# A change to a kernel

A Trainium2 kernel in Tile for eight cores. Each change is traced through the code before it is run; then its result is given, and at the end why.

## The kernel

This version passes the check below. Lines that stand in the diff are not repeated here, as marked.

~~~python
import contextlib
import ml_dtypes
import numpy as np
import concourse.bass as bass
import concourse.tile as tile
from concourse import mybir
F32 = mybir.dt.float32
I32 = mybir.dt.int32
BF = mybir.dt.bfloat16
ALU = mybir.AluOpType
ACTF = mybir.ActivationFunctionType
# ... lines 12 to 17 stand in the diff
EPS = 1e-5
TINY = -1e-30
NC_ = 6
QC = 4 * S
LAST = S - 160
TN = [128] * 5 + [4 * LAST]
NG = 6
def input_shard_spec():
    return {}
def _consts():
    p = np.arange(128)
    s = p % 32
    t32 = np.tile(np.arange(32), 4)
    t19 = np.tile(np.arange(LAST), 4)
    hi = np.zeros((128, D))
    hi[np.arange(64), 128 + np.arange(64)] = 1
    hi[64 + np.arange(64), np.arange(64)] = 1
    mask = np.zeros((128, 204))
    mask[:, :128] = np.where(t32[None, :] > s[:, None], DECAY ** t32[None, :], 0.0)
    mask[:, 128:] = np.where(t19[None, :] > s[:, None], DECAY ** t19[None, :], 0.0)
    j = np.arange(256)
    thr = [np.where(j[None, :] < (128 * t + p)[:, None], TINY, 0.0) for t in range(2)]
    hb = [("eye", np.eye(128)), ("thr0", thr[0]), ("thr1", thr[1]),
          ("iota", np.broadcast_to(np.arange(D)[None, :], (128, D)))]
    h2 = [("ihi", hi), ("d32", np.broadcast_to(DECAY ** t32[None, :], (128, 128))),
          ("d19", np.broadcast_to(DECAY ** t19[None, :], (128, 4 * LAST)))]
    f = [("mask", mask), ("cg", np.stack([DECAY ** (-(32.0 * c + s) - 1.0) for c in range(NC_)], 1))]
    out = []
    for group, dt in ((hb, ml_dtypes.bfloat16), (h2, ml_dtypes.bfloat16), (f, np.float32)):
        off, cols = {}, 0
        for name, a in group:
            off[name] = (cols, cols + a.shape[1])
            cols += a.shape[1]
        out.append((np.concatenate([a for _, a in group], 1).astype(dt), off))
    code = np.ascontiguousarray(np.broadcast_to((15 - np.arange(E, dtype=np.int32))[None, :], (128, E)))
    return out, code
def kernel(tc: tile.TileContext, ins: dict, outs: list) -> None:
    nc = tc.nc
    V = nc.vector
    A = nc.scalar
    G = nc.gpsimd
    T = nc.tensor
    out = outs[0][:, :, :]
    ins = {k: v[tuple(slice(None) for _ in v.shape)] for k, v in ins.items()}
    x = ins["x"]
    ((c1, o1), (c2, o2), (c3, o3)), code = _consts()
    c1_d = nc.inline_tensor(c1, name="c1_d")
    c2_d = nc.inline_tensor(c2, name="c2_d")
    c3_d = nc.inline_tensor(c3, name="c3_d")
    code_d = nc.inline_tensor(code, name="code_d")
    wt_d = nc.dram_tensor("wt_d", [NG, E, 256], BF)
    with contextlib.ExitStack() as es:
        P1 = es.enter_context(tc.sbuf_pool(name="p1", bufs=1))
        W2 = es.enter_context(tc.sbuf_pool(name="w2", bufs=2))
        W3 = es.enter_context(tc.sbuf_pool(name="w3", bufs=3))
        W4 = es.enter_context(tc.sbuf_pool(name="w4", bufs=4))
        PS = es.enter_context(tc.psum_pool(name="ps", bufs=1))
        def ps(tag, bufs, shape=(128, 512), dt=F32):
            return PS.tile(list(shape), dt, tag=tag, bufs=bufs, name=tag)
        def misc(shape=(128, 512), dt=F32):
            return ps("misc", 2, shape, dt)
        def ubank(shape=(128, 512), dt=F32):
            return ps("u", 2, shape, dt)
        def gbank(shape=(128, 512), dt=F32):
            return ps("g", 2, shape, dt)
        def ybank(shape=(128, 2, D), dt=F32):
            return ps("y", 2, shape, dt)
        x0 = P1.tile([128, 1, 2, 2 * D], BF, name="x0")
        xs = P1.tile([128, NB, 2, 2 * D], BF, name="xs")
        k1 = P1.tile([128, c1.shape[1]], BF, name="k1")
        k2 = P1.tile([128, c2.shape[1]], BF, name="k2")
        k3 = P1.tile([128, c3.shape[1]], F32, name="k3")
        cod = P1.tile([128, E], I32, name="cod")
        C1 = lambda n: k1[:, o1[n][0]:o1[n][1]]
        C2 = lambda n: k2[:, o2[n][0]:o2[n][1]]
        C3 = lambda n: k3[:, o3[n][0]:o3[n][1]]
        eye = C1("eye")
        gb_ = P1.tile([128, 3, D], BF, name="gb_")
        tb = P1.tile([128, 1], BF, name="tb")
        wk = P1.tile([128, 4, D], BF, name="wk")
        wv = P1.tile([128, 4, D], BF, name="wv")
        wq = P1.tile([128, 4, D], BF, name="wq")
        wo = P1.tile([128, 2, 512], BF, name="wo")
        wgr = P1.tile([8, 256], BF, name="wgr")
        NE = E + 1
        wul = P1.tile([128, NE, HID], BF, name="wul")
        wgl = P1.tile([128, NE, HID], BF, name="wgl")
        whi = P1.tile([128, NE, HID], BF, name="whi")
        wd = P1.tile([128, NE, D], BF, name="wd")
        brow = P1.tile([64, HID], BF, name="brow")
        bdt = P1.tile([128, D], BF, name="bdt")
        gwl = P1.tile([128, 2, E], BF, name="gwl")
        gbb = P1.tile([128, 2, E], BF, name="gbb")
        pid = nc.sync.partition_id()
        q = nc.sync
        dmy = P1.tile([128, 1], F32, name="dmy")
        V.memset(dmy[:], 0.0)
        A.activation(out=dmy[:], in_=dmy[:], func=ACTF.Silu)
        def bcast(nm, n=D):
            return ins[nm].unsqueeze(0).to_broadcast([128, n])
        def load_x(b):
            q.dma_start(out=xs[:, b:b + 2, :, D:2 * D].rearrange("p b t d -> p (b t) d"),
                        in_=x[bass.ds(pid * NB + b, 2)].rearrange("b (t p) d -> p (b t) d", t=2))
        q.dma_start(out=x0[:, 0, :, D:2 * D], in_=x[0].rearrange("(t p) d -> p t d", t=2))
        q.dma_start(out=gb_[:, 0], in_=bcast("L0_tok_gamma"))
        q.dma_start(out=gb_[:, 1], in_=bcast("L0_tok_w"))
        q.dma_start(out=k1[:], in_=c1_d[:, :])
        q.dma_start(out=wk[:], in_=ins["L0_attn_w_key"].rearrange("(a p) d -> p a d", p=128))
        q.dma_start(out=wv[:], in_=ins["L0_attn_w_value"].rearrange("(a p) d -> p a d", p=128))
        load_x(0)
        load_x(2)
        q.dma_start(out=wq[:], in_=ins["L0_attn_w_query"].rearrange("(a p) d -> p a d", p=128))
        q.dma_start(out=wo[:, 0], in_=ins["L0_attn_w_out"][0:128])
        q.dma_start(out=wo[0:64, 1], in_=ins["L0_attn_w_out"][128:192])
        load_x(4)
        load_x(6)
        g = nc.gpsimd
        G.memset(wgr[:], 0.0)
# ... lines 136 to 159 stand in the diff
        q.dma_start(out=whi[64:128, E], in_=ins["L0_ffn_sWg"][128:192])
        q.dma_start(out=wd[:, E], in_=ins["L0_ffn_sWd"][:, :])
        for e0, e1 in ((0, 3), (3, E)):
            q.dma_start(out=wul[:, e0:e1], in_=ins["L0_ffn_Wu"][e0:e1, 0:128].rearrange("e d h -> d e h"))
            q.dma_start(out=wgl[:, e0:e1], in_=ins["L0_ffn_Wg"][e0:e1, 0:128].rearrange("e d h -> d e h"))
            q.dma_start(out=whi[0:64, e0:e1], in_=ins["L0_ffn_Wu"][e0:e1, 128:192].rearrange("e d h -> d e h"))
            q.dma_start(out=whi[64:128, e0:e1], in_=ins["L0_ffn_Wg"][e0:e1, 128:192].rearrange("e d h -> d e h"))
            q.dma_start(out=wd[:, e0:e1], in_=ins["L0_ffn_Wd"][e0:e1].rearrange("e h d -> h e d"))
        gw = P1.tile([128, D], F32, name="gw")
# ... lines 169 to 194 stand in the diff
                    V.bn_stats(out=st[:, i], in_=xpart(xt, b0 + b, t))
                    V.bn_aggr(out=mv[:, i], in_=st[:, i])
# ... lines 197 to 227 stand in the diff
                T.transpose(t_[0:64, 1, a * 128:(a + 1) * 128], w[:, a, 128:192], eye)
# ... lines 229 to 234 stand in the diff
        T.transpose(wgT[:, 8:16], wgr[:, 128:256], eye[0:8, 0:8])
# ... lines 236 to 241 stand in the diff
            for a in range(2):
                aa = a2 * 2 + a
# ... lines 244 to 290 stand in the diff
                    h = hb * 4 + h4
                    r0 = 64 * (h % 2)
                    for i, (l, r) in enumerate([(kT0, wq), (vT0, woT)]):
                        T.matmul(kv[32 * h4:32 * h4 + 32, i * D:(i + 1) * D],
                                 lhsT=l[r0:r0 + 64, h // 2, 32 * c:32 * c + 32], rhs=r[r0:r0 + 64, h // 2],
# ... lines 296 to 301 stand in the diff
                    T.transpose(kt[:, hb, blk], Kg[:, c, hb, 128 * blk:128 * blk + 128], eye)
            A.activation(out=KT[:, c], in_=kt[:], func=ACTF.Copy, scale=float(DECAY ** (32 * c)))
            if c < NC_ - 1:
                for blk in range(2):
                    for hb in range(2):
# ... lines 307 to 312 stand in the diff
            xD = P1.tile([128, 2, QC], BF, name="xD%d" % qd)
            xTs[qd], xDs[qd] = xT, xD
            for k in range(3):
                pa = banks[0]()
# ... lines 317 to 323 stand in the diff
                if k < 2:
                    G.tensor_tensor(out=xD[:, k, 0:512].rearrange("p (c s) -> p c s", c=4),
                                    in0=xT[:, k, 0:512].rearrange("p (c s) -> p c s", c=4),
                                    in1=C2("d32").unsqueeze(1).to_broadcast([128, 4, 128]), op=ALU.mult)
                yield
                pb = banks[1]((128, QC - 512))
# ... lines 330 to 336 stand in the diff
                    G.tensor_tensor(out=xD[:, k, 512:640], in0=xT[:, k, 512:640], in1=C2("d32"), op=ALU.mult)
                    G.tensor_tensor(out=xD[:, k, 640:QC], in0=xT[:, k, 640:QC], in1=C2("d19"), op=ALU.mult)
                yield
        grp = {}
        def front(gi):
            qd, g3 = divmod(gi, 3)
            xT, xD = xTs[qd], xDs[qd]
            ns = [TN[2 * g3], TN[2 * g3 + 1]]
            last = ns[1] != 128
            h1 = W4.tile([128, 2, D], F32, name="h1")
            xtT = W4.tile([128, 2, 256], BF, name="xtT")
            wbf = W2.tile([128, 2, 128], BF, name="wbf")
            mv2 = W2.tile([128, 2, 2], F32, name="mv2")
            st2 = W2.tile([128, 2, 6], F32, name="st2")
            rst = W2.tile([128, 2], F32, name="rst")
            xt = W2.tile([128, 2, 256], BF, name="xt")
            G.memset(wbf[:], 0.0)
            G.memset(wbf[:, :, 16:17], 1.0)
            sp = misc((128, 2, 2, 128))
            for j in range(2):
                c = 2 * g3 + j
                for hb in range(2):
                    for blk in range(2):
                        T.matmul(sp[:, j, hb, 0:ns[j]], lhsT=KT[:, c, hb, blk], rhs=xT[:, blk, c * 128:c * 128 + ns[j]],
                                 start=(j == 0 and hb == 0 and blk == 0), stop=(blk == 1), skip_group_check=True)
            sT = W2.tile([128, 2, 2, 128], BF, name="sT")
            mk = C3("mask")
            if not last:
                V.tensor_tensor(out=sT[:].rearrange("p j h n -> p (j h) n"), in0=sp[:].rearrange("p j h n -> p (j h) n"),
                                in1=mk[:, 0:128].unsqueeze(1).to_broadcast([128, 4, 128]), op=ALU.mult)
            else:
                V.tensor_tensor(out=sT[:, 0], in0=sp[:, 0], in1=mk[:, 0:128].unsqueeze(1).to_broadcast([128, 2, 128]),
                                op=ALU.mult)
# ... lines 370 to 376 stand in the diff
                cs = slice(c * 128, c * 128 + n)
                o = hp[0:n, j]
                mm = [(hp[0:n, j, 0:128], xT[:, 0, cs], eye), (hp[0:n, j, 128:192], xT[:, 1, cs], C2("ihi")[:, 128:192]),
                      (hp[0:n, j, 0:64], xT[:, 1, cs], C2("ihi")[:, 0:64]), (hp[0:n, j, 64:192], xT[:, 2, cs], eye)]
                mm = [(hp[0:n, j], xT[:, 1, cs], C2("ihi")), mm[0], mm[3]]
                if c > 0:
                    mm += [(o, xD[:, blk, cs], Mb[:, c, blk]) for blk in range(2)]
                mm += [(o, sT[:, j, hb, 0:n], Vp[:, c, hb]) for hb in range(2)]
                for i, (o_, l, r) in enumerate(mm):
                    T.matmul(o_, lhsT=l, rhs=r, start=(i == 0 and j == 0), stop=(i == len(mm) - 1), skip_group_check=True)
            if last:
                V.memset(mv2[:], 1.0)
                G.memset(h1[:, 1], 0.0)
            for j in range(2):
                V.bn_stats(out=st2[0:ns[j], j], in_=hp[0:ns[j], j])
                V.bn_aggr(out=mv2[0:ns[j], j], in_=st2[0:ns[j], j])
            if last:
                A.copy(h1[:, 0], hp[:, 0])
                A.copy(h1[0:ns[1], 1], hp[0:ns[1], 1])
            else:
                A.copy(h1[:], hp[:])
            V.tensor_scalar(out=rst[:], in0=mv2[:, :, 1], scalar1=EPS, scalar2=None, op0=ALU.add)
            G.tensor_tensor(out=rst[:], in0=rst[:], in1=mhalf[:], op=ALU.pow)
            nm2 = W2.tile([128, 2], F32, name="nm2")
            V.scalar_tensor_tensor(out=nm2[:], in0=mv2[:, :, 0], scalar=-1.0, in1=rst[:], op0=ALU.mult, op1=ALU.mult)
            for j in range(2):
                A.activation(out=xt[:, j, 0:D], in_=h1[:, j], func=ACTF.Identity, scale=rst[:, j:j + 1],
# ... lines 404 to 417 stand in the diff
                for blk in range(2):
                    T.matmul(lgp[:, j], lhsT=xtT[:, blk, j * 128:(j + 1) * 128], rhs=gwl[:, blk],
                             start=(j == 0 and blk == 0), stop=(blk == 1), skip_group_check=True)
            lg = W2.tile([128, 2, E], F32, name="lg")
            bc = lambda a: a.unsqueeze(2).to_broadcast([128, 2, E])
            row = lambda a: a.unsqueeze(1).to_broadcast([128, 2, E])
            V.tensor_tensor(out=lg[:], in0=lgp[:], in1=row(gbb[:, 0]), op=ALU.add)
            r3 = W2.tile([128, 2], F32, name="r3")
            V.tensor_reduce(out=r3[:], in_=lg[:], axis=AX.X, op=ALU.max)
            V.tensor_tensor(out=lg[:], in0=lg[:], in1=bc(r3[:]), op=ALU.subtract)
            th = W2.tile([128, 2, E], F32, name="th")
            A.activation(out=th[:], in_=lg[:], func=ACTF.Tanh, scale=0.5)
            V.tensor_scalar(out=lg[:], in0=th[:], scalar1=-1.0, scalar2=1.0, op0=ALU.mult, op1=ALU.add)
            V.reciprocal(lg[:], lg[:])
            pr = W2.tile([128, 2, E], F32, name="pr")
            V.scalar_tensor_tensor(out=pr[:], in0=th[:], scalar=1.0, in1=lg[:], op0=ALU.add, op1=ALU.mult)
            V.tensor_reduce(out=r3[:], in_=pr[:], axis=AX.X, op=ALU.add)
            V.reciprocal(r3[:], r3[:])
            V.tensor_tensor(out=pr[:], in0=pr[:], in1=bc(r3[:]), op=ALU.mult)
            s_ = W2.tile([128, 2, E], F32, name="s_")
            V.tensor_tensor(out=s_[:], in0=pr[:], in1=row(bpos[:]), op=ALU.add)
            gs = W2.tile([128, 2, 8], F32, name="gs")
            s2 = s_[:].rearrange("p t (g k) -> p t g k", k=2)
            V.tensor_tensor(out=gs[:], in0=s2[:, :, :, 0], in1=s2[:, :, :, 1], op=ALU.add)
            crow = lambda n: cod[:, 16 - n:16].unsqueeze(1).to_broadcast([128, 2, n])
            V.scalar_tensor_tensor(out=gs[:].bitcast(I32), in0=gs[:].bitcast(I32), scalar=-16, in1=crow(8),
                                   op0=ALU.bitwise_and, op1=ALU.bitwise_or)
            V.scalar_tensor_tensor(out=s_[:].bitcast(I32), in0=s_[:].bitcast(I32), scalar=-16, in1=crow(16),
                                   op0=ALU.bitwise_and, op1=ALU.bitwise_or)
            m8 = W2.tile([128, 2, 8], F32, name="m8")
            for j in range(2):
                V.max(out=m8[:, j], in_=gs[:, j])
            V.tensor_tensor(out=gs[:], in0=gs[:], in1=m8[:, :, 3:4].to_broadcast([128, 2, 8]), op=ALU.is_ge)
            V.tensor_tensor(out=s2, in0=s2, in1=gs[:].unsqueeze(3).to_broadcast([128, 2, 8, 2]), op=ALU.mult)
            n8 = W2.tile([128, 2, 8], F32, name="n8")
            for j in range(2):
                V.max(out=n8[:, j], in_=s_[:, j])
# ... lines 455 to 474 stand in the diff
        PAIRS = [(E, 0)] + [(e, e + 1) for e in range(1, 15, 2)] + [(15,)]
        def up(gi, pair):
            d = grp[gi]
            xtT = d["xtT"]
            gn = sum(d["ns"])
            U = ubank((128, 2, 256))
            Gt = gbank((128, 2, 256))
            for i, e in enumerate(pair):
                T.matmul(U[:, i, 0:gn], lhsT=wul[:, e], rhs=xtT[:, 0, 0:gn], start=(i == 0), stop=False,
                         skip_group_check=True)
                T.matmul(Gt[:, i, 0:gn], lhsT=wgl[:, e], rhs=xtT[:, 0, 0:gn], start=(i == 0), stop=False,
                         skip_group_check=True)
            for i, e in enumerate(pair):
                T.matmul(U[:, i, 0:gn], lhsT=whi[0:64, e], rhs=xtT[0:64, 1, 0:gn], start=False, stop=True,
                         skip_group_check=True)
                T.matmul(Gt[:, i, 0:gn], lhsT=whi[64:128, e], rhs=xtT[64:128, 1, 0:gn], start=False, stop=True,
                         skip_group_check=True)
            su = W3.tile([128, 2, 256], BF, name="su")
            act = W3.tile([128, 2, 256], BF, name="act")
            for i, e in enumerate(pair):
                A.activation(out=su[:, i, 0:gn], in_=U[:, i, 0:gn], func=ACTF.Silu, bias=bias[:, e:e + 1])
            for i, e in enumerate(pair):
# ... lines 497 to 502 stand in the diff
                res = [(E, act[:, 0]), (0, aw[:, 1])]
            else:
                k = len(pair)
                G.tensor_tensor(out=aw[:, 0:k, 0:gn], in0=act[:, 0:k, 0:gn], in1=d["wb"][:, pair[0]:pair[0] + k, 0:gn],
                                op=ALU.mult)
                res = [(e, aw[:, i]) for i, e in enumerate(pair)]
            return res
        def down(gi, first, res, final):
            d = grp[gi]
            ns = d["ns"]
            if first:
                d["y"] = ybank()
                for j in range(2):
                    T.matmul(d["y"][0:ns[j], j], lhsT=d["wT"][:, j * 128:j * 128 + ns[j]], rhs=bdt[:], start=(j == 0),
                             stop=False, skip_group_check=True)
            y = d["y"]
            for e, a in res:
                for j in range(2):
                    T.matmul(y[0:ns[j], j], lhsT=a[:, j * 128:j * 128 + ns[j]], rhs=wd[:, e], start=False,
                             stop=final, skip_group_check=True)
            if final:
                yo = W2.tile([128, 2, D], BF, name="yo")
                if d["last"]:
                    G.memset(yo[:, 1], 0.0)
                    for j in range(2):
                        V.tensor_tensor(out=yo[0:ns[j], j], in0=y[0:ns[j], j], in1=d["h1"][0:ns[j], j], op=ALU.add)
                else:
                    V.tensor_tensor(out=yo[:], in0=y[:], in1=d["h1"][:], op=ALU.add)
                ev = evs[gi]
                inc = cc.remote_dma_broadcast_einops(ev[:], yo[:].rearrange("p a d -> p (a d)"), remote_sem=cc.sems[gi],
                                                     repeat="R p f -> S p R f")
                cc.wait_inc(cc.sems[gi], inc or 16, acquire=[ev[:]])
        def store(gi):
            if gi < NG - 1:
                for _ in range(5):
                    yield
            ns, ev = grp[gi]["ns"], evs[gi]
            qd, g3 = divmod(gi, 3)
            for j in range(2):
                c = 2 * g3 + j
                n4 = ns[j] // 4
                for b4 in range(4):
                    nc.sync.dma_start(
                        out=out.rearrange("(r w) s d -> s w r d", r=8)[32 * c:32 * c + n4, qd * 4 + b4],
# ... lines 547 to 583 stand in the diff
~~~

## The check

Each version is built for the chip and then run in the instruction-level simulator with its race detector on. The run must end, and the outputs must be finite and agree with the reference within bounds. A version can fail by a data race, a semaphore race, a deadlock, NaN or inf, wrong values, a read of memory that it has not written, or a refusal by the build. The simulator fills memory that was never written with NaN and refuses most reads of bytes that still belong to an earlier tile. Tile gives a tile its slot at its first write; tiles of one tag take their slots in the order in which the code first writes them, while other ready work may be reordered; a deadlock over slots is found when the kernel is built.

## Change 1, to the kernel above

~~~diff
--- before.py
+++ after.py
@@ -12,6 +12,8 @@
 AX = mybir.AxisListType
 PE = mybir.EngineType.PE
 SP = mybir.EngineType.SP
+DVE = mybir.EngineType.DVE
+ACT = mybir.EngineType.Activation
 NB, D, S = 8, 192, 179
 NH, E, HID = 8, 16, 128
 DECAY = 0.95
@@ -136,24 +138,24 @@
         g.dma_start(out=gb_[:, 2], in_=bcast("L0_tok_beta"))
         g.dma_start(out=tb[:], in_=bcast("L0_tok_b", 1))
         g.dma_start(out=wgr[:, 0:D], in_=ins["L0_attn_w_gate"][:, :])
-        g.dma_start(out=k3[:], in_=c3_d[:, :])
-        g.dma_start(out=k2[:], in_=c2_d[:, :])
         mhalf = P1.tile([128, 2], F32, name="mhalf")
-        V.memset(mhalf[:], -0.5)
-        V.memset(bdt[:], 0.0)
-        V.memset(gwl[:], 0.0)
-        V.memset(brow[:], 0.0)
+        G.memset(mhalf[:], -0.5)
+        G.memset(bdt[:], 0.0)
+        G.memset(gwl[:], 0.0)
+        G.memset(brow[:], 0.0)
+        q.dma_start(out=k3[:], in_=c3_d[:, :])
+        q.dma_start(out=k2[:], in_=c2_d[:, :])
         q.dma_start(out=gwl[:, 0], in_=ins["L0_ffn_gate_w"][0:128])
         q.dma_start(out=gwl[0:64, 1], in_=ins["L0_ffn_gate_w"][128:192])
         q.dma_start(out=gbb[:, 0], in_=bcast("L0_ffn_gate_b", E))
         q.dma_start(out=gbb[:, 1], in_=bcast("L0_ffn_bias", E))
         q.dma_start(out=cod[:], in_=code_d[:, :])
-        g.dma_start(out=brow[0:16], in_=ins["L0_ffn_bu"][:, :])
-        g.dma_start(out=brow[16:17], in_=ins["L0_ffn_sbu"].unsqueeze(0))
-        g.dma_start(out=brow[32:48], in_=ins["L0_ffn_bg"][:, :])
-        g.dma_start(out=brow[48:49], in_=ins["L0_ffn_sbg"].unsqueeze(0))
-        g.dma_start(out=bdt[0:16], in_=ins["L0_ffn_bd"][:, :])
-        g.dma_start(out=bdt[16:17], in_=ins["L0_ffn_sbd"].unsqueeze(0))
+        q.dma_start(out=brow[0:16], in_=ins["L0_ffn_bu"][:, :])
+        q.dma_start(out=brow[16:17], in_=ins["L0_ffn_sbu"].unsqueeze(0))
+        q.dma_start(out=brow[32:48], in_=ins["L0_ffn_bg"][:, :])
+        q.dma_start(out=brow[48:49], in_=ins["L0_ffn_sbg"].unsqueeze(0))
+        q.dma_start(out=bdt[0:16], in_=ins["L0_ffn_bd"][:, :])
+        q.dma_start(out=bdt[16:17], in_=ins["L0_ffn_sbd"].unsqueeze(0))
         q.dma_start(out=wul[:, E], in_=ins["L0_ffn_sWu"][0:128])
         q.dma_start(out=wgl[:, E], in_=ins["L0_ffn_sWg"][0:128])
         q.dma_start(out=whi[0:64, E], in_=ins["L0_ffn_sWu"][128:192])
@@ -169,26 +171,23 @@
         cst = P1.tile([128, 1], F32, name="cst")
         junk0 = P1.tile([128, D], F32, name="junk0")
         eyef = P1.tile([128, 128], F32, name="eyef")
-        V.tensor_tensor(out=gw[:], in0=gb_[:, 0], in1=gb_[:, 1], op=ALU.mult)
-        V.scalar_tensor_tensor(out=junk0[:], in0=gb_[:, 2], scalar=1.0, in1=gb_[:, 1], op0=ALU.mult, op1=ALU.mult,
-                               accum_out=cst[:])
-        V.tensor_tensor(out=cst[:], in0=cst[:], in1=tb[:], op=ALU.add)
-        V.tensor_copy(eyef[:], eye)
         def lnpart(xt, b, t):
             return xt[:, b, t, 0:D]
         def xpart(xt, b, t):
             return xt[:, b, t, D:2 * D]
         def blk3(xt, b, t, k):
             return xt[:, b, t, 128 * k:128 * k + 128]
-        def stats(xt, b0, nb, nm, pool_oh):
+        def stats(xt, b0, nb, nm, oh_eng):
             n2 = nb * 2
             st = P1.tile([128, n2, 6], F32, name=nm + "st")
             mv = P1.tile([128, n2, 2], F32, name=nm + "mv")
             dc = P1.tile([128, n2], F32, name=nm + "dc")
             rs = P1.tile([128, n2], F32, name=nm + "rs")
+            nmr = P1.tile([128, n2], F32, name=nm + "nmr")
             sc = P1.tile([128, n2], F32, name=nm + "sc")
             rk = P1.tile([128, n2], F32, name=nm + "rk")
             oh = P1.tile([128, nb, 2, D], BF, name=nm + "oh")
+            ohs[nm] = oh
             for b in range(nb):
                 for t in range(2):
                     i = b * 2 + t
@@ -197,31 +196,57 @@
                     j = W2.tile([128, D], BF, name="junk")
                     V.scalar_tensor_tensor(out=j[:], in0=xpart(xt, b0 + b, t), scalar=mv[:, i, 0:1], in1=gw[:],
                                            op0=ALU.subtract, op1=ALU.mult, accum_out=dc[:, i:i + 1])
-            V.tensor_scalar(out=rs[:], in0=mv[:, :, 1], scalar1=EPS, scalar2=None, op0=ALU.add)
-            G.tensor_tensor(out=rs[:], in0=rs[:], in1=mhalf[:, 0:1].to_broadcast([128, n2]), op=ALU.pow)
-            nmr = P1.tile([128, n2], F32, name=nm + "nmr")
-            V.scalar_tensor_tensor(out=nmr[:], in0=mv[:, :, 0], scalar=-1.0, in1=rs[:], op0=ALU.mult, op1=ALU.mult)
+                    if i == n2 - 1:
+                        V.tensor_scalar(out=rs[:], in0=mv[:, :, 1], scalar1=EPS, scalar2=None, op0=ALU.add)
+                        G.tensor_tensor(out=rs[:], in0=rs[:], in1=mhalf[:, 0:1].to_broadcast([128, n2]), op=ALU.pow)
+                    yield
             V.tensor_tensor(out=sc[:], in0=dc[:], in1=rs[:], op=ALU.mult)
             V.tensor_scalar(out=sc[:], in0=sc[:], scalar1=cst[:], scalar2=None, op0=ALU.add)
-            for b in range(nb):
+            V.scalar_tensor_tensor(out=nmr[:], in0=mv[:, :, 0], scalar=-1.0, in1=rs[:], op0=ALU.mult, op1=ALU.mult)
+            def spread(b):
                 sb = (ubank if b % 2 else gbank)((128, 256))
                 for t in range(2):
                     i = b * 2 + t
                     T.matmul(sb[:, t * 128:(t + 1) * 128], lhsT=sc[:, i:i + 1].to_broadcast([128, 128]),
                              rhs=eyef[:], start=(t == 0), stop=True, skip_group_check=True)
+                    A.activation(out=lnpart(xt, b0 + b, t), in_=xpart(xt, b0 + b, t), func=ACTF.Identity,
+                                 scale=rs[:, i:i + 1], bias=nmr[:, i:i + 1])
+                return sb
+            sb = spread(0)
+            yield
+            for b in range(nb):
+                nx = spread(b + 1) if b + 1 < nb else None
                 for t in range(2):
                     i = b * 2 + t
-                    A.activation(out=lnpart(xt, b0 + b, t), in_=xpart(xt, b0 + b, t), func=ACTF.Identity,
-                                 scale=rs[:, i:i + 1], bias=nmr[:, i:i + 1])
                     j = W2.tile([128, 256], BF, name="junk2")
                     V.scalar_tensor_tensor(out=j[:], in0=sb[:], scalar=sc[:, i:i + 1], in1=C1("thr%d" % t),
                                            op0=ALU.subtract, op1=ALU.is_gt, accum_out=rk[:, i:i + 1])
-                    (G if pool_oh else V).tensor_scalar(out=oh[:, b, t], in0=C1("iota"), scalar1=rk[:, i:i + 1],
-                                                        scalar2=None, op0=ALU.is_equal)
-            return oh
-        oh0 = stats(x0, 0, 1, "z", False)
+                    oh_eng.tensor_scalar(out=oh[:, b, t], in0=C1("iota"), scalar1=rk[:, i:i + 1],
+                                         scalar2=None, op0=ALU.is_equal)
+                sb = nx
+                yield
+        ohs = {}
+        order = es.enter_context(contextlib.ExitStack())
+        order.enter_context(tc.manual_schedule(engines={PE, DVE, ACT, SP}))
+        wz = P1.tile([128, 256], BF, name="wz")
+        G.memset(wz[:], 0.0)
+        def warm(n):
+            t_ = misc((128, 256))
+            for _ in range(n):
+                T.matmul(t_[:], lhsT=wz[:, 0:128], rhs=wz[:], start=True, stop=True)
+        warm(24)
+        z = stats(x0, 0, 1, "z", V)
+        o = stats(xs, 0, 4, "o", V)
+        w_ = stats(xs, 4, 4, "w", G)
+        V.tensor_copy(eyef[:], eye)
+        V.tensor_tensor(out=gw[:], in0=gb_[:, 0], in1=gb_[:, 1], op=ALU.mult)
+        next(z)
+        next(z)
+        V.scalar_tensor_tensor(out=junk0[:], in0=gb_[:, 2], scalar=1.0, in1=gb_[:, 1], op0=ALU.mult, op1=ALU.mult,
+                               accum_out=cst[:])
+        V.tensor_tensor(out=cst[:], in0=cst[:], in1=tb[:], op=ALU.add)
         wT = {}
-        for nm, w in (("k", wk), ("v", wv)):
+        def turn(nm, w):
             t_ = ubank((128, 2, 512), BF)
             for a in range(4):
                 T.transpose(t_[:, 0, a * 128:(a + 1) * 128], w[:, a, 0:128], eye)
@@ -229,6 +254,9 @@
             wT[nm] = P1.tile([128, 2, 512], BF, name="wT" + nm)
             A.copy(wT[nm][:, 0], t_[:, 0])
             A.copy(wT[nm][0:64, 1], t_[0:64, 1])
+        turn("k", wk)
+        next(z)
+        turn("v", wv)
         wgT = misc((128, 16), BF)
         wgs = P1.tile([128, 16], BF, name="wgs")
         T.transpose(wgT[:, 0:8], wgr[:, 0:128], eye[0:8, 0:8])
@@ -236,6 +264,17 @@
         A.copy(wgs[:], wgT[:])
         wge = P1.tile([128, 16, 64], BF, name="wge")
         G.tensor_copy(wge[:], wgs[:].unsqueeze(2).to_broadcast([128, 16, 64]))
+        next(o)
+        next(z)
+        lnT0 = P1.tile([128, 2, D], BF, name="lnT0")
+        tp = misc((128, 2, D))
+        for blk in range(2):
+            for t in range(2):
+                T.matmul(tp[:, blk], lhsT=blk3(x0, 0, t, blk), rhs=ohs["z"][:, 0, t], start=(t == 0), stop=(t == 1),
+                         skip_group_check=True)
+        V.memset(lnT0[:, :, S:D], 0.0)
+        next(o)
+        V.tensor_copy(lnT0[:, :, 0:S], tp[:, :, 0:S])
         woT = P1.tile([128, 4, D], BF, name="woT")
         for a2 in range(2):
             t_ = misc((128, 2, 256), BF)
@@ -244,47 +283,36 @@
                 T.transpose(t_[:, a, 0:128], wo[:, 0, aa * 128:(aa + 1) * 128], eye)
                 T.transpose(t_[:, a, 128:192], wo[0:64, 1, aa * 128:(aa + 1) * 128], eye[0:64, 0:64])
             A.activation(out=woT[:, 2 * a2:2 * a2 + 2], in_=t_[:, :, 0:D], func=ACTF.Copy, scale=0.05)
-        lnT0 = P1.tile([128, 2, D], BF, name="lnT0")
-        tp = misc((128, 2, D))
-        for blk in range(2):
-            for t in range(2):
-                T.matmul(tp[:, blk], lhsT=blk3(x0, 0, t, blk), rhs=oh0[:, 0, t], start=(t == 0), stop=(t == 1),
-                         skip_group_check=True)
-        V.memset(lnT0[:, :, S:D], 0.0)
-        V.tensor_copy(lnT0[:, :, 0:S], tp[:, :, 0:S])
         kT0 = P1.tile([128, 4, D], BF, name="kT0")
         vT0 = P1.tile([128, 4, D], BF, name="vT0")
         kb = [slice(0, 128), slice(0, 64)]
         for a in range(4):
             kv = ubank((128, 2, D))
             zz = gbank((128, D))
+            for blk in range(2):
+                T.matmul(zz[:], lhsT=wge[kb[blk], 8 * blk + 2 * a:8 * blk + 2 * a + 2].rearrange("p a c -> p (a c)"),
+                         rhs=lnT0[kb[blk], blk], start=(blk == 0), stop=(blk == 1))
             for i, nm in enumerate("kv"):
                 for blk in range(2):
                     T.matmul(kv[:, i], lhsT=wT[nm][kb[blk], blk, a * 128:(a + 1) * 128], rhs=lnT0[kb[blk], blk],
                              start=(i == 0 and blk == 0), stop=(blk == 1), skip_group_check=True)
-            for blk in range(2):
-                T.matmul(zz[:], lhsT=wge[kb[blk], 8 * blk + 2 * a:8 * blk + 2 * a + 2].rearrange("p a c -> p (a c)"), rhs=lnT0[kb[blk], blk], start=(blk == 0), stop=(blk == 1))
             th = W2.tile([128, D], F32, name="th0")
             A.activation(out=th[:], in_=zz[:], func=ACTF.Tanh, scale=0.5)
             A.copy(kT0[:, a], kv[:, 0])
+            next(o)
             V.scalar_tensor_tensor(out=vT0[:, a], in0=th[:], scalar=1.0, in1=kv[:, 1], op0=ALU.add, op1=ALU.mult)
-        oh = [None, None]
-        oh[0] = stats(xs, 0, 4, "o", False)
-        bT = misc((128, 64), BF)
-        T.transpose(bT[:], brow[:], eye[0:64, 0:64])
+        next(o)
+        next(o)
         bias = P1.tile([128, 64], F32, name="bias")
-        A.copy(bias[:], bT[:])
         bmin = P1.tile([128, 1], F32, name="bmin")
-        V.tensor_reduce(out=bmin[:], in_=gbb[:, 1], axis=AX.X, op=ALU.min)
         bpos = P1.tile([128, E], F32, name="bpos")
-        V.tensor_scalar(out=bpos[:], in0=gbb[:, 1], scalar1=bmin[:], scalar2=None, op0=ALU.subtract)
         Kg = P1.tile([128, NC_, 2, 256], BF, name="Kg")
         Vp = P1.tile([128, NC_, 2, D], BF, name="Vp")
         KT = P1.tile([128, NC_, 2, 2, 128], BF, name="KT")
         Mb = P1.tile([128, NC_, 2, D], BF, name="Mb")
         G.memset(Kg[:, :, :, D:256], 0.0)
         mps = ybank()
-        for c in range(NC_):
+        def chunk(c):
             for hb in range(2):
                 kv = (ubank if hb else gbank)((128, 2 * D))
                 for h4 in range(4):
@@ -296,6 +324,7 @@
                                  start=(i == 0), stop=(i == 1), tile_position=(r0, 32 * h4), skip_group_check=True)
                 A.activation(out=Kg[:, c, hb, 0:D], in_=kv[:, 0:D], func=ACTF.Copy, scale=C3("cg")[:, c:c + 1])
                 V.tensor_copy(Vp[:, c, hb], kv[:, D:2 * D])
+            yield
             kt = misc((128, 2, 2, 128), BF)
             for hb in range(2):
                 for blk in range(2):
@@ -307,6 +336,7 @@
                         T.matmul(mps[:, blk], lhsT=Kg[:, c, hb, 128 * blk:128 * blk + 128], rhs=Vp[:, c, hb],
                                  start=(c == 0 and hb == 0 and blk == 0), stop=(hb == 1), skip_group_check=True)
                 A.activation(out=Mb[:, c + 1], in_=mps[:], func=ACTF.Copy, scale=float(DECAY ** (32 * (c + 1))))
+            yield
         xTs, xDs = {}, {}
         def gather(qd, banks):
             xT = P1.tile([128, 3, QC], BF, name="xT%d" % qd)
@@ -317,7 +347,7 @@
                 for b4 in range(4):
                     for t in range(2):
                         o = pa[:].rearrange("p (c b s) -> p c b s", c=4, b=4)[:, :, b4]
-                        r = oh[qd][:, b4, t, 0:128].rearrange("p (c s) -> p c s", c=4)
+                        r = ohs['ow'[qd]][:, b4, t, 0:128].rearrange("p (c s) -> p c s", c=4)
                         T.matmul(o, lhsT=blk3(xs, qd * 4 + b4, t, k), rhs=r, start=(b4 == 0 and t == 0), stop=(t == 1),
                                  skip_group_check=True)
                 V.tensor_copy(xT[:, k, 0:512], pa[:])
@@ -330,7 +360,7 @@
                 for b4 in range(4):
                     for (a0, n0, n1) in ((b4 * 32, 128, 160), (128 + b4 * LAST, 160, S)):
                         for t in range(2):
-                            T.matmul(pb[:, a0:a0 + n1 - n0], lhsT=blk3(xs, qd * 4 + b4, t, k), rhs=oh[qd][:, b4, t, n0:n1],
+                            T.matmul(pb[:, a0:a0 + n1 - n0], lhsT=blk3(xs, qd * 4 + b4, t, k), rhs=ohs['ow'[qd]][:, b4, t, n0:n1],
                                      start=(b4 == 0 and t == 0 and n0 == 128), stop=(t == 1), skip_group_check=True)
                 A.copy(xT[:, k, 512:QC], pb[:])
                 if k < 2:
@@ -370,7 +400,6 @@
                 V.tensor_tensor(out=sT[:, 1, :, 0:ns[1]], in0=sp[:, 1, :, 0:ns[1]],
                                 in1=mk[:, 128:128 + ns[1]].unsqueeze(1).to_broadcast([128, 2, ns[1]]), op=ALU.mult)
             yield
-            yield
             hp = misc((128, 2, D))
             for j in range(2):
                 c, n = 2 * g3 + j, ns[j]
@@ -404,14 +433,12 @@
                              bias=nm2[:, j:j + 1])
             G.tensor_copy(xt[:, :, D:256], xt[:, :, 128:D])
             yield
-            yield
-            yield
             tp2 = misc((128, 2, 256), BF)
             for j in range(2):
                 for blk in range(2):
                     T.transpose(tp2[:, blk, j * 128:(j + 1) * 128], xt[:, j, 128 * blk:128 * blk + 128], eye)
             A.copy(xtT[:], tp2[:])
-            yield
+            grp[gi] = dict(h1=h1, xtT=xtT, ns=ns, last=last)
             yield
             lgp = misc((128, 2, E))
             for j in range(2):
@@ -455,20 +482,18 @@
             V.tensor_tensor(out=s_[:], in0=s_[:], in1=n8[:, :, 3:4].to_broadcast([128, 2, E]), op=ALU.is_ge)
             V.scalar_tensor_tensor(out=wbf[:, :, 0:E], in0=s_[:], scalar=2.5, in1=pr[:], op0=ALU.mult, op1=ALU.mult)
             yield
-            yield
-            yield
-            yield
             wTt = W3.tile([128, 256], BF, name="wTt")
             wtp = misc((128, 2, 128), BF)
             for j in range(2):
                 T.transpose(wtp[:, j], wbf[:, j], eye)
             A.copy(wTt[:], wtp[:].rearrange("p a b -> p (a b)"))
             wb = W3.tile([128, E, 256], BF, name="wb")
-            nc.sync.dma_start(out=wt_d[gi], in_=wTt[0:E, :])
-            grp[gi] = dict(h1=h1, xtT=xtT, wT=wTt, wb=wb, ns=ns, last=last)
-            yield
-            yield
-            nc.sync.dma_start(out=wb[:], in_=wt_d[gi].unsqueeze(0).to_broadcast([128, E, 256]))
+            if gi:
+                nc.sync.dma_start(out=wt_d[gi], in_=wTt[0:E, :])
+            grp[gi].update(wT=wTt, wb=wb)
+            yield
+            if gi:
+                nc.sync.dma_start(out=wb[:], in_=wt_d[gi].unsqueeze(0).to_broadcast([128, E, 256]))
             yield
         evs = [P1.tile([128, 8, 2 * D], BF, name="ev%d" % i) for i in range(NG)]
         cc = es.enter_context(tc.collective(replica_groups=[list(range(8))], shared_outs=[e_[:] for e_ in evs], sems=NG))
@@ -497,6 +522,13 @@
                 V.scalar_tensor_tensor(out=act[:, i, 0:gn], in0=Gt[:, i, 0:gn], scalar=bias[:, 32 + e:33 + e],
                                        in1=su[:, i, 0:gn], op0=ALU.add, op1=ALU.mult)
             aw = W3.tile([128, 2, 256], BF, name="aw")
+            if gi == 0:
+                bk = misc((128, 2, 256))
+                es_ = [e for e in pair if e < E]
+                for i, e in enumerate(es_):
+                    T.matmul(bk[:, i], lhsT=eye[:, e:e + 1].to_broadcast([128, 128]), rhs=d["wT"][:], start=(i == 0),
+                             stop=True, skip_group_check=True)
+                A.copy(d["wb"][:, es_[0]:es_[0] + len(es_)], bk[:, 0:len(es_)])
             res = []
             if pair[0] == E:
                 G.tensor_tensor(out=aw[:, 1, 0:gn], in0=act[:, 1, 0:gn], in1=d["wb"][:, 0, 0:gn], op=ALU.mult)
@@ -547,37 +579,52 @@
                         in_=ev[b4 * n4:(b4 + 1) * n4, :, j * D:(j + 1) * D])
                     if b4 % 2 == 1:
                         yield
-        for _ in gather(0, (ubank, gbank)):
-            pass
-        with tc.manual_schedule(engines={PE}):
-            f0, f1 = front(0), front(1)
-            live = [f0, f1]
-            while live:
-                for f in list(live):
-                    if next(f, StopIteration) is StopIteration:
-                        live.remove(f)
-        oh[1] = stats(xs, 4, 4, "w", True)
+        def step(*gens):
+            for g_ in gens:
+                next(g_, None)
+        ck = [chunk(c) for c in range(NC_)]
+        step(o, ck[0], o, ck[0], ck[1], o, ck[1], o, o)
+        bT = misc((128, 64), BF)
+        T.transpose(bT[:], brow[:], eye[0:64, 0:64])
+        A.copy(bias[:], bT[:])
+        V.tensor_reduce(out=bmin[:], in_=gbb[:, 1], axis=AX.X, op=ALU.min)
+        V.tensor_scalar(out=bpos[:], in0=gbb[:, 1], scalar1=bmin[:], scalar2=None, op0=ALU.subtract)
+        g0, g1 = gather(0, (ubank, gbank)), gather(1, (misc, misc))
+        step(ck[2], g0, g0, g0, g0, ck[2], g0, g0)
+        F = [front(i) for i in range(NG)]
+        step(F[0], w_, ck[3], w_, ck[3], F[0], w_, F[1], w_, ck[4], w_, w_, F[0], ck[4], F[1], ck[5], w_, F[0], w_,
+             ck[5], w_, F[1], w_, w_, F[0], F[1], w_, w_)
+        order.close()
         with tc.manual_schedule(engines={PE, SP}):
-            bg = [gather(1, (misc, misc)), front(2)]
+            at = {}
+            def plan(slot, g_):
+                at.setdefault(slot, []).append(g_)
+            plan(2, F[1])
+            plan(4, F[1])
+            for i, sl in enumerate((0, 2, 5, 7, 12, 13)):
+                plan(sl, F[2])
+            for sl in (1, 2, 3, 4, 5, 6):
+                plan(sl, g1)
+            for i in range(3, NG):
+                for off in (0, 2, 5, 7, 15, 16):
+                    plan(9 * (i - 2) - 2 + off, F[i])
             pend = []
+            stores = []
             def finish():
                 a = pend.pop(0)
                 down(*a)
                 if a[3]:
-                    bg.append(store(a[0]))
+                    stores.append(store(a[0]))
             for gi in range(NG):
-                if gi + 2 < NG and gi > 0:
-                    bg.append(front(gi + 2))
                 for p, pair in enumerate(PAIRS):
                     res = up(gi, pair)
                     pend.append((gi, p == 0, res, p == len(PAIRS) - 1))
-                    for f in list(bg):
-                        if next(f, StopIteration) is StopIteration:
-                            bg.remove(f)
+                    step(*at.get(9 * gi + p, []))
+                    step(*stores)
                     if len(pend) > 2:
                         finish()
             while pend:
                 finish()
-            for f in bg:
+            for f in stores:
                 for _ in f:
                     pass
~~~

### Trace

1. The hunks, in order.
 - Enums `DVE` and `ACT` are added.
 - The `mhalf`, `bdt`, `gwl` and `brow` memsets go to Pool. The `k2`, `k3`, `brow` and `bdt` loads go to SP.
 - `stats` becomes a generator with a helper `spread` (PSUM tags u and g). Results go into `ohs`.
 - A `manual_schedule` over PE, DVE, ACT and SP opens. `wz` and `warm` (misc) are new.
 - `turn`, the `lnT0` block and the kT0/vT0 loop are interleaved with `next(z)` and `next(o)`.
 - `chunk(c)` becomes a generator with two yields. `gather` reads `ohs['ow'[qd]]`.
 - `front` loses yields, sets `grp[gi]` earlier and skips the DRAM bounce for gi 0. `up` fills `wb` for gi 0 through a misc bank.
 - The driver becomes fixed step lists and a slot plan.

2. Moved loads. `q.dma_start(out=brow[0:16], ...)` leaves the Pool queue, and the Trainium skill's DMA page allows a cast only there. The passing code already loads other inputs into BF tiles from SP, among them `wk` and `gbb`; `k2` and `k3` have constants of matching dtype. The dtypes of `L0_ffn_bu` and its kin are not printed, and no line shows them differing. Memset-then-DMA on `brow`, `bdt` and `gwl` is a tracked write-after-write, and none of these is PSUM, so Pool may write them.

3. `z`: does every operand exist in time? With nb=1 there are two statistics trips. Two `next(z)` follow the write of `gw`. `cst` is written next, then the third `next(z)` reads it in `scalar1=cst[:]` and runs `spread(0)`, which reads `eyef`, already copied. The fourth writes `ohs["z"]` before the `tp` matmuls read it. `lnpart` of `x0` is written in `spread`, also before. `ohs = {}` runs before the first `next`. Closed.

4. `o`: n2 is 8. The calls are one after `wge`, one after the `lnT0` memset, four in the `a` loop and two after it: eight. `step(o, ck[0], o, ck[0], ck[1], o, ck[1], o, o)` holds five more: spread 0, then b=0,1,2,3. So `ohs['o']` is full before `g0`, and xs batches 0 to 3 are normalised.

5. `w_` needs 13. The long list gives 1 after the first F[0], 2 between the ck[3] entries, 3 after the next F[0], 4 after F[1], 5 and 6 after ck[4], then 7 before F[0], 8 after it, 9 after ck[5], 10 and 11 after F[1], and 12 and 13 at the end. Correction: position 4 is followed by ck[4], and 5 and 6 follow that ck[4], so the numbering holds. All 13 run, and `ohs['w']` is complete before `g1` at slot 1.

6. Can the banks held over a yield in `stats` deadlock engines that now keep code order? Spread 0 holds one g bank. ck[0] takes the other g bank and one u bank, and releases both in its own segment by the Kg and Vp copies. The next `o` writes spread 1 into u and reads spread 0's g bank. ck[1] takes one g and one u beside spread 1's u. The next `o` writes spread 2 (g) and reads spread 1. No tag has three live tiles. For `w_`, spread 0 comes at call 9, followed by ck[5]'s second half (misc only) and F steps (misc only). For `z`, one g bank is held while `turn("v", wv)` uses u; `zz` comes after its read. Closed: every slot wait points to a read earlier in code.

7. Misc has two slots. `wgT`, each `kt`, `sp`, `hp`, `tp2`, `lgp`, `wtp` and `bk` are written and evacuated within one segment. `tp` spans only a DVE-only `next(o)` before its copy. `warm`'s tile is written 24 times and never read; it is released after its last write, and `wz` is set by `G.memset(wz[:], 0.0)` first.

8. Chunks and fronts. Six chunks get two steps each: ck[0] and ck[1] in the first list, ck[2] around `g0`, ck[3] to ck[5] in the long one. Their second halves run in order of c, so `start=(c == 0 ...)` on `mps` remains first. F[0] uses c=0,1 after ck[1]; F[1] uses c=2,3 and starts after ck[3]'s second step. Mb[3] was written by chunk 2. F[2] needs c=4,5 and starts at slot 0 of the main loop. `g0` gets six steps before F[0].

9. `front` now has six segments by the printed yields. F[0] takes five steps: `wTt` and `grp[0].update` are done before `up(0, ...)`, and the sixth is empty for gi 0. F[1] takes four, then slots 2 (store to `wt_d`) and 4 (load of `wb`), needed at slot 9. F[2] ends at 13, needed at 18. F[3] runs 7, 9, 12, 14, 22, 23, needed at 27; F[4] ends at 32 for 36; F[5] at 41 for 45. `PAIRS` has 1+7+1=9 entries, matching the factor 9. `g1` runs in slots 1 to 6, before F[3] looks up `xTs[1]` at 7.

10. Slots of W2, W3 and W4.
 - `wbf` (2) lives from segment 1 to 5. F[2] at slot 0 reuses F[0]'s, already transposed. F[3] at 7 reuses F[1]'s (slot 2), F[4] at 16 F[2]'s (12), F[5] at 25 F[3]'s (22).
 - `h1` (4): F[4] writes at 18, and gi 0's final `down` is popped at slot 10. F[5] writes at 27, and gi 1's final is at 19.
 - `wb` (3): F[3] loads at 23, gi 0's last read is at 8; F[4] at 32 against 17; F[5] at 41 against 26.
 - First writes of `wb` keep order: gi 0 in `up` at slot 0, gi 1 at slot 4.
 - `aw` (3): two pending results plus the new one make three.

11. gi 0's `wb`. `lhsT=eye[:, e:e + 1].to_broadcast([128, 128])` with `rhs=d["wT"][:]` yields row e of `wT` on all partitions. All 128 rows of `wT` are finite: `wbf` is memset to 0, then 1 in column 16, then the gates. `bk` is 2·256·4 = 2048 bytes, one bank. `start=(i == 0)` clears the bits once, and i=1 writes disjoint columns whose bits are clear, so it overwrites. Pair (E, 0) copies one row into `wb[:, 0:1]`; (15,) copies row 15. ACT reads PSUM legally; Pool reads only SBUF.

12. DRAM bounce: store and load of `wt_d[gi]` are one yield apart on SP. Queue order is not completion order by the skill's DMA page, but the RAW on `wt_d[gi]` is a dependency Tile records; a yield never gave the order. SP stores for gi wait on peers' `down(gi)`, which needs nothing from SP that is queued behind such a store. Each `evs[gi]` and `cc.sems[gi]` remains its own.

13. The collective is entered while `order` is open and outlives `order.close()`. What its entry emits is not printed, so this stays a residual doubt. SBUF growth is `wz`, 512 bytes; a rough sum of the printed tiles is below 203 KiB.

14. Weighing: no count is off and no read precedes its writer. The riskiest new access is the `spread` bank held over a yield, closed by the next `stats` step reading `in0=sb[:]` before a third tile of that tag. The forecast is a pass.

Verdict before the run: it passes the check (chance of passing: 80 in 100).

### Result

The version passed the check.

## Why change 1 passed

A near version read memory that it had not written, or went out of bounds:

~~~text
concourse.bass_interp.WorkerFailure: Worker process crashed during simulation: 1 (exit code 1), 2 (exit code 1), 3 (exit code 1), 4 (exit code 1), 5 (exit code 1), 6 (exit code 1), 7 (exit code 1), 8 (exit code 1)
Worker 1 raised RuntimeError: Attempt to read data for sbuf tensor ooh_286 (id: 55) accessed memory that's uninitialized
(The other workers' errors are in this exception's `raised`, and on stderr.)
~~~

From that version to this one:

~~~diff
--- before.py
+++ after.py
@@ -584,5 +584,5 @@
                 next(g_, None)
         ck = [chunk(c) for c in range(NC_)]
-        step(ck[0], o, ck[0], ck[1], o, ck[1], o, o)
+        step(o, ck[0], o, ck[0], ck[1], o, ck[1], o, o)
         bT = misc((128, 64), BF)
         T.transpose(bT[:], brow[:], eye[0:64, 0:64])
~~~

The easiest place to break is the count of `next` calls on `o`. With nb=4, `stats` yields 8 times in the statistics loop, once after `sb = spread(0)`, and once per batch: 13. Only the last four calls write `oh[:, b, t]`, so call 13 alone writes batch 3.

The printed calls are one after `wge`, one after the `lnT0` memset, four in the `a` loop and two after it, which makes 8. `step(o, ck[0], o, ck[0], ck[1], o, ck[1], o, o)` adds 5 and reaches 13 before `g0` starts. `gather(0, ...)` then reads `ohs['ow'[qd]][:, b4, t, 0:128]` for b4 = 0 to 3.

The near version's list began with `ck[0]` and held four `o`, so it stopped at 12. Batch 3's `lnpart` was already written by the `spread(3)` inside call 12, but `oh[:, 3]` was not, and no later line advances `o`. The message names `ooh_286`, the tile named `nm + "oh"` with nm "o", as uninitialized. Its read is likely gather's rhs for b4 = 3.

The rule comes from the check: a version can fail by a read of memory that it has not written. Tile orders accesses that the code emits; it cannot supply a write that was never emitted.

The trace in hindsight. Step 4 decided it: eight calls plus five make 13, so `ohs['o']` is full before `g0`. That is the count the near version missed by one. Step 14 ranked the `spread` bank held over a yield as riskiest, while the near run points to step 4's count; step 6's conclusion about that bank also holds on recount.

One detail of step 6 is false: it puts `ck[5]`'s second half after call 9 of `w_`, but in the list that second `ck[5]` stands just before call 9, as step 5 says, and only one `F[1]` step (misc only) lies between calls 9 and 10. The conclusion is unchanged.

Step 2 rested on input dtypes that are not printed, and step 13 on the unprinted work of entering the collective while `order` is open and on a rough space sum. The result settles all three for the build and the simulator. No chip run is shown.

To carry over. When a helper becomes a generator advanced by hand, count its yields against every `next` and `step` entry before the first consumer, and check what the last call writes.
